# A change to a kernel

A Trainium2 kernel in raw Bass. Each change is traced through the code before it is run; then its result is given, and at the end why.

## The inputs

From the reference program:

~~~python
kernel_name = 'mk_adaln_attn_ffn_d2_seqx_r8_f1a274'
~~~

The reference program's inputs, by name, type and shape:

~~~text
x: float32 [4, 256, 256]
fside_BxSxS_0: float32 [4, 256, 256]
cond_512: float32 [4, 64]
L0_cond_w: float32 [256]
L0_cond_u: float32 [256]
L0_attn_Wq: float32 [256, 256]
L0_attn_Wk: float32 [256, 256]
L0_attn_Wv: float32 [256, 256]
L0_attn_Wo: float32 [256, 256]
L0_cond2_w: float32 [256]
L0_cond2_u: float32 [256]
L0_ffn_w1: float32 [1024, 256]
L0_ffn_g1: float32 [256]
L0_ffn_w2: float32 [1024, 256]
L0_ffn_g2: float32 [256]
L0_ffn_w3: float32 [256, 1024]
L0_ffn_g3: float32 [1024]
L1_cond_w: float32 [256]
L1_cond_u: float32 [256]
L1_attn_in_proj_w: float32 [1344, 256]
L1_attn_conv_w: float32 [768, 4]
L1_attn_conv_b: float32 [768]
L1_attn_dt_bias: float32 [64]
L1_attn_A_log: float32 [64]
L1_attn_D: float32 [64]
L1_attn_norm_w: float32 [512]
L1_attn_out_proj_w: float32 [256, 512]
L1_cond2_w: float32 [256]
L1_cond2_u: float32 [256]
L1_ffn_w_gate: float32 [8, 256]
L1_ffn_w1: float32 [8, 704, 256]
L1_ffn_w2: float32 [8, 256, 704]
L1_ffn_w3: float32 [8, 704, 256]
~~~

## The kernel

This version passes the check below. Parts that the changes do not touch are left out, as marked.

~~~python
import concourse.bass as bass
from concourse import mybir
from contextlib import ExitStack
from math import exp
P = 128
B, T, D = 4, 256, 256
N = B * T
CT = D // P
NT = N // P
HALF = 512
NCH = N // HALF
NH, HD = 16, 16
# ... lines 13 to 22 left out
NE, FF = 8, 704
UNIT = P // 2
NU = 2 * (N * 2 // P + NE // 2)
# ... lines 26 to 42 left out
def build(nc, a, arow, ypair, out):
    F = mybir.dt.float32
    BF = mybir.dt.bfloat16
# ... lines 46 to 50 left out
    with ExitStack() as ctx:
# ... lines 52 to 62 left out
        xT = sb("xT", [P, CT, N])
        A = sb("A", [P, CT, N])
        R = sb("R", [P, 4, NCH, CT * HALF])
# ... lines 66 to 75 left out
        iota = sb("iota", [P, NE])
# ... lines 77 to 90 left out
        wgate = sb("wgate", [P, CT, NE])
# ... lines 92 to 117 left out
        qT, kT = [by_half(13), R[:, 0].rearrange("p c (a n) -> p c a n", a=CT)], by_half(15)
# ... lines 119 to 123 left out
        pt_mid = [R[:, 3, c] for c in range(NCH)]
# ... lines 125 to 149 left out
        sg = R[:, 0:2].rearrange("p m c n -> p (m c n)").rearrange("p (i n) -> p i n", i=NT)
# ... lines 151 to 159 left out
        xw = [w.rearrange("p (c n) -> p c n", c=NC) for w in
              (arena[:, 16 * K + 512:18 * K + 512], R[:, 2].rearrange("p c n -> p (c n)"))]
# ... lines 162 to 180 left out
        xtok = A[:].rearrange("p a n -> p (a n)").rearrange("p (i n) -> p i n", i=NT)
# ... lines 182 to 190 left out
        hb = [R[:, 0].rearrange("p c n -> p (c n)")[:, 768 * i:768 * (i + 1)] for i in range(2)]
        spent_gate = R[:, 1].rearrange("p c n -> p (c n)")
        posoh = spent_gate[:, 0:512].bitcast(BF).rearrange("p (s i n) -> p s i n", s=2, i=NT)
# ... lines 194 to 198 left out
        again = sb("again", [P, 2 * NE])
        iop = sb("iop", [P, UNIT])
# ... lines 201 to 203 left out
        ub = sb("ub", [P, P], BF)
        oneb = sb("oneb", [P, P], BF)
        lg = sb("lg", [P, NT, NE])
        top = dmats[1][:, 512:512 + NT * NE].rearrange("p (i e) -> p i e", i=NT)
        tix = sb("tix", [P, NT, NE], U32)
        tixf = dmats[1][:, 576:576 + NT * NE].rearrange("p (i e) -> p i e", i=NT)
        oh = dmats[1][:, 384:384 + 2 * NT * NE].rearrange("p (s i e) -> p s i e", s=2, i=NT)
        mb = sb("mb", [P, NT, NE], BF)
        pick = dmats[1][:, 640:640 + 2 * NT * NE].rearrange("p (s i e) -> p s i e", s=2, i=NT)
        pick2 = dmats[1][:, 768:768 + 4 * NT * NE].rearrange("p (i l e) -> p i l e", i=2 * NT, l=2)
        rnk = sb("rnk", [P, 2, NT])
        pos = sb("pos", [P, 2, NT])
# ... lines 216 to 221 left out
        nunit = sb("nunit", [P, NE])
        fullodd, cum, etab = (sb(n, [P, 2, NE]) for n in ("fullodd", "cum", "etab"))
        ble = dmats[1][:, 0:FETCHES * 2 * NE].rearrange("p (b l e) -> p b l e", b=FETCHES, l=2)
# ... lines 225 to 231 left out
        PS = ctx.enter_context(nc.psum_tensor("PS", [P, 8, HALF], F))
        PSB = PS[:, :, :].rearrange("p b n -> p (b n)")
        def bank(i, n=HALF):
            return PS[:, i, 0:n]
# ... lines 236 to 243 left out
        NAMES = """dve_self act_self pool_self pe_cond act_cond dve_fmin act_euk dve_fc dve_den act_guess dve_R dve_scan
            act_wabs act_ek pe_wsum dve_winv act_tanh dve_tern act_exw act_atanh dve_ln act_sg dve_A pe_q pe_k pe_v
            act_q dve_k dve_v pe_sc dve_max act_exp pe_pt act_pt pe_z dve_zn pe_wo dve_x pe_at act_atok dve_xq pe_h
            act_sw dve_h act_ss3 pool_z3 dve_scale3 act_y3 dve_hq pe_hqt pe_o act_o pe_ot pe_gate act_gate pe_xbc
            act_cv dve_cv act_xc pe_dt dve_dtx act_sp2 dve_dt pe_tok dve_tok pool_stp pe_seg act_seg pool_m pe_yd
            pe_yo dve_hg act_opw pe_op pe_lg dve_mask pe_rank dve_tab pe_xtok act_xtok pe_xbt act_xbt act_si dve_hb
# ... lines 250 to 252 left out
        S = {n: sem(n) for n in NAMES}
        def chained(eng, own):
            count = {}
            def done(ins, name=own):
                count[name] = count.get(name, 0) + 1
                ins.then_inc(S[name], 1)
                eng.wait_ge(S[name], count[name])
# ... lines 260 to 264 left out
        def _(sp):
# ... lines 266 to 272 left out
            load(xT[:], a["xT"], "x")
            for w, n in enumerate(("w1T", "w2T", "w3T")):
                load(R[:, 1 + w].rearrange("p c n -> p (c n)"), a[n], "ffn")
# ... lines 276 to 281 left out
            for n, m in (("inproj", inproj), ("outproj", outproj), ("convw", convw), ("convb", convb), ("dtb", dtb),
                         ("alog", alog), ("dskip", dskip), ("normw", normw), ("wgate", wgate), ("gtf", gtf), ("lef", lef),
                         ("cmask", cmask)):
                load(m[:], a[n], "ssd")
            for n, m in (("uiota", uiota), ("within_of", within_of), ("again", again), ("iop", iop), ("pcol", pcol),
# ... lines 287 to 298 left out
            for n in range(FETCHES):
# ... lines 300 to 304 left out
                e = sp.value_load(tab[0:1, n:n + 1], min_val=0, max_val=NE - 1)
# ... lines 306 to 317 left out
        def _(pool):
# ... lines 319 to 328 left out
            def roots(c):
                t = slice(4 * c, 4 * c + 4)
                pool.wait_ge(S["dve_msq"], c + 1)
                pool.tensor_tensor(root[:, t], msq[:, t], half[:].broadcast_to([P, 4]), ALU.pow).then_inc(S["pool_root"], 1)
                done(pool.tensor_tensor(rms1[:, t], msq[:, t], mhalf[:].broadcast_to([P, 4]), ALU.pow))
            def out_scales(c):
                t, four = slice(4 * c, 4 * c + 4), [P, 4, 2]
                pool.wait_ge(S["dve_den"], 8 + c + 1)
                done(pool.tensor_tensor(oscale[:, t, :], den[:, t, :], rms1[:, t].unsqueeze(2).broadcast_to(four), ALU.mult))
                pool.tensor_tensor(oscale[:, t, :], oscale[:, t, :], wat[:, 0:2].unsqueeze(1).broadcast_to(four), ALU.mult)\
# ... lines 339 to 344 left out
            def roots3(p):
                t = slice(2 * p, 2 * p + 2)
                pool.wait_ge(S["act_ss3"], 2 * p + 2)
                done(pool.tensor_scalar(msq3[:, t], ss3[:, t], 1.0 / H, 1e-8, ALU.mult, ALU.add))
                pool.tensor_tensor(root3[:, t], msq3[:, t], half[:].broadcast_to([P, 2]), ALU.pow).then_inc(S["pool_root"], 1)
                done(pool.tensor_tensor(rms3[:, t], msq3[:, t], mhalf[:].broadcast_to([P, 2]), ALU.pow))
                done(pool.tensor_scalar(rms3[:, t], rms3[:, t], wat[:, 2:3], None, ALU.mult))
            def out_scales3(p):
                t = slice(2 * p, 2 * p + 2)
# ... lines 354 to 367 left out
            def steps(i):
                if i >= 2:
                    pool.wait_ge(S["pe_seg"], 4 * (i - 1))
                pool.tensor_tensor(stp[i % 2], dA[:, i, :].unsqueeze(2).broadcast_to([P, SH, Q]),
                                   step[:].unsqueeze(1).broadcast_to([P, SH, Q]), ALU.mult).then_inc(S["pool_stp"], 1)
            def masked_decay(i, half):
# ... lines 374 to 376 left out
                pool.tensor_tensor(part, part, gm[i % 2].unsqueeze(1).broadcast_to([P, 32, Q]), ALU.mult).then_inc(S["pool_m"], 1)
# ... lines 378 to 410 left out
        def _(act):
            done = chained(act, "act_self")
            sc = nc.scalar
            LN_EXP = "natural_log_exp_and_others"
            sc.preload_act_table(ACT.Sigmoid)
            act.wait_ge(S["pe_cond"], 1)
            sc.activation(tf[:], bank(7, B), ACT.Sigmoid).then_inc(S["act_cond"], 1)
            sc.preload_act_table_set(LN_EXP)
# ... lines 419 to 451 left out
            def bonus(i):
# ... lines 453 to 455 left out
                for ct in range(CT):
                    cols = slice(ct * HALF, (ct + 1) * HALF)
# ... lines 458 to 469 left out
            for w in range(3):
                done(sc.activation(A[:].rearrange("p a n -> p (a n)"), R[:, 1 + w].rearrange("p c n -> p (c n)"), ACT.Abs,
                                   accum_out=wabs[:, w:w + 1]), "act_wabs")
            def sigmoid_x(m, c):
                act.wait_ge(ld["x"], 16)
                if m:
                    act.wait_ge(S["dve_x"], [0, 4, X_ATT + 4, X_FFN + 4][m] + 4 * c)
                sc.activation(A[:, :, c * HALF:(c + 1) * HALF], xT[:, :, c * HALF:(c + 1) * HALF], ACT.Sigmoid)\
                    .then_inc(S["act_sg"], 1)
            sigmoid_x(0, 0)
            sigmoid_x(0, 1)
            act.wait_ge(S["dve_winv"], 1)
            for w in range(3):
                wv = R[:, 1 + w].rearrange("p c n -> p (c n)")
                sc.activation(wv, wv, ACT.Tanh, scale=winv[:, w:w + 1]).then_inc(S["act_tanh"], 1)
            sc.preload_act_table_set(LN_EXP)
# ... lines 486 to 532 left out
                if u:
                    pt_copy(u - 1)
                if u in (9, 10):
                    queries(1, u - 9, 5)
                if u % 2 and u >= 3:
                    turned_sums(u // 2 - 1)
                for n in PARTS[u]:
                    gate_part(n)
            sc.preload_act_table(ACT.Sigmoid)
            pt_copy(31)
            sigmoid_x(1, 0)
            turned_sums(15)
            sigmoid_x(1, 1)
            sc.preload_act_table(ACT.Silu)
# ... lines 547 to 552 stand in the diff
                    act.wait_ge(S["pe_h"], k + 1)
                    if k >= 2:
                        act.wait_ge(S["dve_h"], k - 1)
                    sc.activation(sw[k % 2], bank(2 * (k % 2)), ACT.Silu, scale=oscale[:, i, 0:1]).then_inc(S["act_sw"], 1)
            def squares(i):
                act.wait_ge(S["dve_h"], 2 * i + 2)
                done(sc.activation(sq3, hh[i % 2], ACT.Square, accum_out=ss3[:, i:i + 1]), "act_ss3")
            def scaled(i):
                act.wait_ge(S["dve_scale3"], i // 2 + 1)
                if i >= 2:
                    act.wait_ge(S["dve_hq"], i - 1)
                sc.activation(y3[i % 2], z3[i % 4], ACT.Identity, scale=iscale3[:, i:i + 1], bias=magic[:])\
                    .then_inc(S["act_y3"], 1)
            def out_rows(i):
# ... lines 567 to 572 left out
            for s in range(NT + 6):
# ... lines 574 to 579 left out
                if s == NT:
                    sc.preload_act_table(ACT.Sigmoid)
                if 0 <= s - 3 < NT:
                    scaled(s - 3)
                if s == 10:
                    sigmoid_x(2, 0)
            sigmoid_x(2, 1)
            act.wait_ge(ld["ssd"], 12 * 16)
            sc.preload_act_table_set(LN_EXP)
# ... lines 589 to 629 left out
            sc.preload_act_table_set(LN_EXP)
# ... lines 631 to 656 left out
            def inverse_root(i):
                act.wait_ge(S["pe_op"], i + 1)
                if i >= 2:
                    act.wait_ge(S["dve_x"], X_FFN + i - 1)
                done(sc.activation(rsb[i % 2], bank(3, P), ACT.Ln, scale=1.0 / DIN, bias=eps5[:]))
                sc.activation(rsb[i % 2], rsb[i % 2], ACT.Exp, scale=-0.5).then_inc(S["act_rs"], 1)
            for q in range(4):
                decays(0, q)
            by_chunk(0)
            for i in range(NT):
                state(i, 1)
                if i + 1 < NT:
                    decays(i + 1, 0)
                    decays(i + 1, 1)
                state(i, 2)
                state(i, 3)
                if i + 1 < NT:
                    decays(i + 1, 2)
                    decays(i + 1, 3)
                if i % 2 == 0:
# ... lines 677 to 688 stand in the diff
            def token_rows(c):
                act.wait_ge(S["pe_at"], c + 5)
                sc.activation(rows[:, 4 * c:4 * c + 4, :], PSB[:, (4 + 2 * c) * HALF:(6 + 2 * c) * HALF].rearrange("p (i n) -> p i n", i=4),
                              ACT.Copy).then_inc(S["act_atok"], 1)
            def token_x(c):
# ... lines 694 to 705 stand in the diff
            sc.activation(tokv[:].rearrange("p s i h v b -> p (s i h) v b")[:, :, 1, :], here[:].rearrange("p i (h b) -> p (i h) b", h=2),
                          ACT.Copy, scale=pcol[:]).then_inc(S["act_xtok"], 1)
            sc.preload_act_table(ACT.Silu)
            def turned_block(b):
                act.wait_ge(S["pe_xbt"], b + 1)
                if b >= 2:
                    act.wait_ge(S["pe_up"], 3 * (b - 1))
                sc.activation(xbT[b % 2].rearrange("p k n -> p (k n)"), bank(6, 256), ACT.Copy).then_inc(S["act_xbt"], 1)
            def silu_block(s):
                kind, u, w = STEPS[s][0], 3 * (s % 2), sl[s % 2]
                if s >= 2:
                    if STEPS[s - 2][0] == "whole":
                        act.wait_ge(S["dve_hb"], s - 1)
                    else:
                        act.wait_ge(S["pe_ht"], TURNED[s - 2])
                m = UNIT if kind == "one" else P
# ... lines 722 to 751 left out
        def _(dve):
# ... lines 753 to 761 left out
            done(v.tensor_tensor(dec[:], ew[:].unsqueeze(3).broadcast_to([P, 4, CT, B]),
                                 hf[:].unsqueeze(1).unsqueeze(1).broadcast_to([P, 4, CT, B]), ALU.mult), "dve_dec")
# ... lines 764 to 772 left out
            def inputs(c):
                bs = slice(c * B // NCH, (c + 1) * B // NCH)
                done(v.tensor_tensor(tiles(fc[:, c, :]), tiles(fT[:, c, :]),
                                     cb[:, bs].unsqueeze(1).unsqueeze(3).broadcast_to([P, CT, B // NCH, T]), ALU.mult))
                dve.wait_ge(S["act_ek"], c + 1)
                done(v.tensor_tensor(ekv[:, c, :], ek[:, c, :], fc[:, c, :], ALU.mult), "dve_fc")
            def gate_step(i, k):
# ... lines 780 to 801 left out
                if k == 6:
                    done(v.scalar_tensor_tensor(R[:, m, c, :], nf, -1.0, df, ALU.mult, ALU.mult), "dve_R")
            def gate(m, c):
                dve.wait_ge(S["act_sg"], 2 * m + c + 1)
                a_ = A[:, :, c * HALF:(c + 1) * HALF]
                done(v.tensor_tensor(a_, a_, R[:, m, c, :].rearrange("p (a n) -> p a n", a=CT), ALU.mult), "dve_A")
# ... lines 808 to 829 left out
            gate(0, 0)
# ... lines 831 to 833 left out
            def ternary(w):
                dve.wait_ge(S["act_tanh"], w + 1)
                done(v.tensor_scalar(wter[:, w, :], R[:, 1 + w].rearrange("p c n -> p (c n)"), MAGIC, MAGIC,
# ... lines 837 to 840 left out
            done(v.tensor_scalar(ub[:], negmask[:], 0.0, None, ALU.is_lt))
            done(v.tensor_copy(oneb[:], ones[:]))
# ... lines 843 to 846 left out
            def add_attention(i):
                dve.wait_ge(S["pe_wo"], i + 1)
                sl = xT[:, :, i * P:(i + 1) * P]
                done(v.tensor_tensor(sl, sl, PS[:, 7, 0:256].rearrange("p (a n) -> p a n", a=CT), ALU.add), "dve_x")
# ... lines 851 to 864 left out
            def gate_part(n):
# ... lines 866 to 868 left out
                if n == 3:
                    gate(0, 1)
# ... lines 871 to 894 left out
            def add_x(psum, mt, ch, name):
                sl = xT[:, mt, ch * HALF:(ch + 1) * HALF]
# ... lines 897 to 902 left out
            gate(1, 0)
            gate(1, 1)
# ... lines 905 to 912 left out
            def denominators(c):
                t = slice(4 * c, 4 * c + 4)
                dve.wait_ge(S["pool_root"], c + 1)
                done(v.scalar_tensor_tensor(den[:, t, :], root[:, t].unsqueeze(2).broadcast_to([P, 4, 2]), 1e-4, peak[:, t, :],
                                            ALU.mult, ALU.max), "dve_den")
                done(v.reciprocal(iden[:, t, :], den[:, t, :]), "dve_iden")
            def quantised(c):
                cols = slice(c * HALF, (c + 1) * HALF)
                dve.wait_ge(S["pe_rows"], c + 1)
                for l in range(2):
                    for ct in range(CT):
                        done(v.scalar_tensor_tensor(yq[l][:, ct, :], A[:, ct, cols], g127[:, ct, l:l + 1],
# ... lines 925 to 936 left out
            def add_tok(i):
                dve.wait_ge(S["pe_ot"], i + 1)
                sl = xT[:, :, i * P:(i + 1) * P]
                done(v.tensor_tensor(sl, sl, PS[:, 7, 0:256].rearrange("p (a n) -> p a n", a=2), ALU.add), "dve_x")
# ... lines 941 to 951 left out
            def scales3(p):
                t = slice(2 * p, 2 * p + 2)
# ... lines 954 to 968 left out
            for s in range(NT + 6):
# ... lines 970 to 981 left out
                if s == 11:
                    gate(2, 0)
            gate(2, 1)
# ... lines 985 to 989 left out
            done(v.tensor_tensor(dt, bank(0).rearrange("p (i h) -> p i h", i=NT),
                                 dtb[:].unsqueeze(1).broadcast_to([P, NT, SH]), ALU.add), "dve_dtx")
            dve.wait_ge(S["act_sp2"], 1)
            done(v.scalar_tensor_tensor(dt, dt, 0.0, ut.rearrange("p (i h) -> p i h", i=NT), ALU.max, ALU.add))
            done(v.tensor_tensor(dA, dt, anegb[:].unsqueeze(1).broadcast_to([P, NT, SH]), ALU.mult), "dve_dt")
# ... lines 995 to 1006 left out
            def per_head(w, m):
                return w.unsqueeze(2).broadcast_to([m, SH, SP_])
# ... lines 1009 to 1026 left out
            def gated(i):
# ... lines 1028 to 1033 left out
                done(v.tensor_tensor(u[:, :, 1:, :], yo[:, :, 1:, :],
                                     es[:, 1:, i, :].rearrange("p c h -> p h c").unsqueeze(3).broadcast_to(later), ALU.mult))
# ... lines 1036 to 1039 left out
                else:
                    full = [P, 16, NC, SP_]
                    done(v.tensor_tensor(vv4, chunked(bank(5)),
                                         est[:, :, i // 2, :].rearrange("p c h -> p h c").unsqueeze(3).broadcast_to(full), ALU.mult))
# ... lines 1044 to 1046 left out
            def add_out(i):
                dve.wait_ge(S["act_rs"], i + 1)
                t2 = t1.rearrange("p (a n) -> p a n", a=CT)
                done(v.tensor_tensor(t2, PS[:, 3, 256:512].rearrange("p (a n) -> p a n", a=CT),
                                     rsb[i % 2].unsqueeze(1).broadcast_to([P, CT, P]), ALU.mult))
                sl = xT[:, :, i * P:(i + 1) * P]
                done(v.tensor_tensor(sl, sl, t2, ALU.add), "dve_x")
            dve.wait_ge(S["act_xc"], 6)
            front(0)
            dve.wait_ge(S["act_gate"], NT)
            for i in range(NT):
                if i:
                    gated(i - 1)
                if i >= 2:
# ... lines 1061 to 1079 stand in the diff
                    done(v.tensor_tensor(oh[:, s, h, :], iota[:].unsqueeze(1).broadcast_to(b48),
# ... lines 1081 to 1103 stand in the diff
                done(v.tensor_scalar(full, full, MAGIC, MAGIC, ALU.add, ALU.subtract))
                done(v.scalar_tensor_tensor(odd, full, -2.0, nunit[:], ALU.mult, ALU.add))
                done(v.tensor_tensor_scan(cum[:].rearrange("p l e -> p (l e)"), again[:], fullodd[:].rearrange("p l e -> p (l e)"), 0.0,
                                          ALU.mult, ALU.add))
                each = [P, FETCHES, NE]
                for l in range(2):
                    done(v.tensor_tensor(ble[:, :, l, :], cum[:, l, :].unsqueeze(1).broadcast_to(each),
                                         within_of[:, l, :].unsqueeze(2).broadcast_to(each), ALU.is_le))
                done(v.tensor_reduce(tabf[:], ble[:].rearrange("p b l e -> p b (l e)"), X, ALU.add))
                done(v.tensor_copy(tabu[:], tabf[:]))
                done(v.tensor_scalar(tab[:], tabu[:], NE - 1, None, ALU.bitwise_and), "dve_tab")
                done(v.scalar_tensor_tensor(etab[:, 0, :], cum[:, 0, :], 2.0, nunit[:], ALU.mult, ALU.subtract))
                done(v.tensor_tensor(etab[:, 1, :], cum[:, 1, :], etab[:, 0, :], ALU.add))
                done(v.scalar_tensor_tensor(etab[:, 1, :], etab[:, 1, :], LASTU + 1.0, odd, ALU.subtract, ALU.mult))
            def tokens_of_blocks():
                each = [P, 2 * NT, NE]
                for l in range(2):
                    done(v.tensor_tensor(pick2[:, :, l, :], oh[:].rearrange("p s i e -> p (s i) e"),
                                         etab[:, l, :].unsqueeze(1).broadcast_to(each), ALU.mult))
                done(v.tensor_reduce(fromtab[:], pick2[:], X, ALU.add))
                q16 = quo[:].rearrange("p s i -> p (s i)")
                done(v.tensor_tensor(unit[:], fromtab[:, :, 0], q16, ALU.add))
                done(v.scalar_tensor_tensor(fromtab[:, :, 1], q16, 0.0, fromtab[:, :, 1], ALU.is_equal, ALU.mult))
                done(v.tensor_tensor(unit[:], unit[:], fromtab[:, :, 1], ALU.subtract))
                each = [P, 2 * NT, NU]
                done(v.tensor_tensor(here[:], uiota[:].unsqueeze(1).broadcast_to(each), unit[:].unsqueeze(2).broadcast_to(each),
                                     ALU.is_equal), "dve_tokv")
                each = [P, 2 * NT, BLK]
                for l in range(2):
                    done(v.tensor_tensor(tokv[:].rearrange("p s i h v b -> p (s i) h v b")[:, :, l, 0, :], here[:, :, BLK * l:BLK * l + BLK],
                                         tcol[:].rearrange("p s i -> p (s i)").unsqueeze(2).broadcast_to(each), ALU.mult), "dve_tokv")
                dve.wait_ge(S["pe_ids"], 1)
                done(v.tensor_copy(spare[:], PS[:, 0, 64 + BLK:64 + 2 * BLK]))
                done(v.scalar_tensor_tensor(idf[:], PS[:, 0, 64:64 + BLK], float(P), spare[:], ALU.mult, ALU.add))
# ... lines 1138 to 1152 stand in the diff
                h = hb[s % 2]
                if kind == "whole":
                    if s >= 2:
                        dve.wait_ge(S["pe_y"], s - 1)
                    dve.wait_ge(S["act_si"], 2 * s + 2)
                    done(v.tensor_tensor(h[:, 512:640], w[:, 512:640], PS[:, u + 1, 256:384], ALU.mult))
                    done(v.tensor_tensor(h[0:64, 640:768], PS[64:128, u + 1, 128:256], w[0:64, 640:768], ALU.mult))
                    dve.wait_ge(S["pe_up"], 3 * s + 3)
                    done(v.tensor_tensor(h[:, 0:512], w[:, 0:512], bank(u + 2), ALU.mult), "dve_hb")
                elif kind == "two":
                    dve.wait_ge(S["act_si"], 2 * s + 2)
                    done(v.tensor_tensor(w[:, 512:640], w[:, 512:640], PS[:, u + 1, 128:256], ALU.mult))
                    done(v.tensor_tensor(w[:, 640:704], w[:, 640:704], PS[:, u + 1, 320:384], ALU.mult))
                    dve.wait_ge(S["pe_up"], 3 * s + 3)
# ... lines 1167 to 1171 left out
            def turned_hidden(s):
# ... lines 1173 to 1179 left out
                else:
                    done(v.tensor_copy(h[:, 0:640].rearrange("p (f n) -> p f n", f=5)[:, :, 0:UNIT],
                                       bank(u, 5 * UNIT).rearrange("p (f n) -> p f n", f=5)))
                    done(v.tensor_copy(h[0:64, 640:640 + UNIT], PS[0:64, u, 5 * UNIT:6 * UNIT]), "dve_ht")
# ... lines 1184 to 1190 left out
            for q in range(4):
# ... lines 1192 to 1195 left out
                two = slice(2 * q, 2 * q + 2)
                done(v.tensor_tensor(xtok[:, two, :], xtok[:, two, :], yw[:, two, :], ALU.add), "dve_out")
        @block.tensor
        def _(pe):
            mm = nc.tensor.matmul
            def acc(dst, pairs, name=None):
                for n, (l, r) in enumerate(pairs):
                    last = mm(dst, l, r, start=(n == 0), stop=(n == len(pairs) - 1))
                if name:
                    last.then_inc(S[name], 1)
                return last
            pe.wait_ge(ld["small"], 64)
            acc(bank(7, B), [(ones[0:64, :], condT[:, :])], "pe_cond")
            pe.wait_ge(S["act_wabs"], 3)
            acc(bank(6, 3), [(ones[:], wabs[:])], "pe_wsum")
            pe.wait_ge(ld["attn"], 48)
            pe.wait_ge(ld["const"], 6 * 16)
            def query_or_key(ch, mt, qk, b):
                acc(bank(b), [(wqkv[:, qk, kt, mt * P:(mt + 1) * P], A[:, kt, ch * HALF:(ch + 1) * HALF]) for kt in range(CT)],
                    "pe_q" if qk == 0 else "pe_k")
            def value(i, dst):
                acc(dst, [(A[:, kt, i * P:(i + 1) * P], wqkv[:, 2, kt, :]) for kt in range(CT)], "pe_v")
            pe.wait_ge(S["dve_A"], 1)
# ... lines 1219 to 1225 left out
            def second_half(u):
                if u == 9:
                    pe.wait_ge(S["dve_A"], 2)
# ... lines 1229 to 1246 left out
            def scores(u):
# ... lines 1248 to 1256 left out
                for j in (0, 2, 1, 3):
                    r = 32 * (2 * (g % 2) + j // 2)
                    mm(PS[:, 2 * (u % 2) + j // 2, (j % 2) * 256:(j % 2) * 256 + n], qT[j % 2][r:r + 32, ch, ct, t:t + P],
                       kT[r:r + 32, ch, ct, (b % 2) * T:(b % 2) * T + n], start=(j % 2 == 0), stop=False)
                for j in range(2):
                    o = PS[:, 2 * (u % 2) + j, :].rearrange("p (e s) -> p e s", e=2)[:, :, tt * P:n]
                    last = mm(o, identb[:], negmask[:].unsqueeze(1).broadcast_to([P, 2, P]), start=False, stop=True)
                last.then_inc(S["pe_sc"], 1)
            def turn(u):
                tt = (u // 4) % 2
                pe.wait_ge(S["act_exp"], 4 * (u + 1))
                if u >= 1:
                    pe.wait_ge(S["act_pt"], u)
                if u == 12:
                    pe.wait_ge(S["dve_k"], 4)
                if u == 20:
                    pe.wait_ge(S["dve_v"], 8)
                for j in range(4):
                    for k in range(tt + 1):
                        c = (j * (tt + 1) + k) * P
                        last = nc.tensor.transpose(PSB[:, 4 * HALF + c:4 * HALF + c + P],
                                                   pr[u % 2][:, j, k * P:(k + 1) * P], ident[:])
                last.then_inc(S["pe_pt"], 1)
            def values(u):
# ... lines 1281 to 1286 left out
                if u % 2 == 0 and p >= 2:
                    pe.wait_ge(S["dve_zn"], p - 1)
                    if p % 2:
                        pe.wait_ge(S["dve_x"], p // 2)
                o = 128 * (u % 2)
                for k in range(tt + 1):
                    for j in range(4):
                        last = mm(PS[32 * j:32 * j + 32, 6 + p % 2, o:o + P], vv[:, 2 * b + k, 4 * g + j, :],
                                  pt(u)[:, (j * (tt + 1) + k) * P:(j * (tt + 1) + k + 1) * P], start=(k == 0), stop=(k == tt))
                last.then_inc(S["pe_z"], 1)
                if u % 2:
                    pe.wait_ge(S["dve_rinv"], p + 1)
                    for h in range(8):
                        j, o = h % 4, 256 + 128 * (h // 4)
                        last = mm(PS[32 * j:32 * j + 32, 6 + p % 2, o:o + P], rinv[:, p % 2, h:h + 1].broadcast_to([P, VW]), ident[:],
                                  start=True, stop=True)
                    last.then_inc(S["pe_r"], 1)
            def project(i):
                pe.wait_ge(S["dve_zn"], 2 * i + 2)
                for mt in range(CT):
                    last = acc(PS[:, 7, mt * P:(mt + 1) * P],
# ... lines 1308 to 1314 left out
            for u in range(34):
                if u + 1 < 32:
                    scores(u + 1)
                if 1 <= u < 33:
                    turn(u - 1)
# ... lines 1320 to 1325 left out
            def turn_in(p):
                pe.wait_ge(S["pool_diag"], 1)
                pe.wait_ge(S["dve_A"], 3 + p // 2)
                if p == 3:
                    pe.wait_ge(S["dve_peak"], 1)
                for i in (2 * p, 2 * p + 1):
                    o = bank(PEAK_BANK[p] + i % 2).rearrange("p (l a n) -> p a l n", l=2, a=CT)
                    for ct in range(CT):
                        last = mm(o[:, ct], A[:, ct, i * P:(i + 1) * P], diagg[:, ct], start=True, stop=True)
                last.then_inc(S["pe_at"], 1)
            def square_sums(c):
                pe.wait_ge(S["act_sq"], c + 1)
                for i in range(4):
                    last = acc(PS[:, 4 + 3 * c, i:i + 1], [(sqf[c][:, ct, i * P:(i + 1) * P], ones[:, 0:1]) for ct in range(CT)])
                last.then_inc(S["pe_ss"], 1)
            def scale_rows(c):
                pe.wait_ge(S["dve_iden"], c + 1)
                pe.wait_ge(S["dve_peak"], c + 2)
                for l in range(2):
                    for i in range(4):
                        last = mm(PS[:, ROWS_BANK[c] + l, i * P:(i + 1) * P],
                                  iden[:, 4 * c + i, l:l + 1].broadcast_to([P, P]), ident[:], start=True, stop=True)
                last.then_inc(S["pe_rows"], 1)
            def hidden(i):
                pe.wait_ge(S["dve_xq"], 2 * (i // 4) + 2)
                for k in (2 * i, 2 * i + 1):
                    if k >= 2:
                        pe.wait_ge(S["dve_h"], k - 1)
                    for l in range(2):
                        last = acc(bank(2 * (k % 2) + l),
# ... lines 1356 to 1366 left out
            def down(i):
# ... lines 1368 to 1370 left out
                acc(bank(4, D), [(hqT[i % 2][:, k, :], wter[:, 2, k * D:(k + 1) * D]) for k in range(HT)],
                    "pe_o")
            def turn_out(i):
                pe.wait_ge(S["act_o"], i + 1)
                if i:
                    pe.wait_ge(S["dve_x"], X_ATT + i)
# ... lines 1377 to 1379 left out
            def steps_in(ch):
                pe.wait_ge(ld["ssd"], 12 * 16)
                pe.wait_ge(S["dve_A"], 5 + ch)
                for i in range(4 * ch, 4 * ch + 4):
                    acc(PS[:, 0, i * SH:(i + 1) * SH], [(A[:, kt, i * P:(i + 1) * P], inproj[:, kt, PROJ - SH:PROJ])
                                                        for kt in range(CT)], "pe_dt")
            def conv_half(n, ch):
                c0 = DIN + XBC_ORDER[n] * P
                acc(bank(XBC_BANK[n] + ch), [(inproj[:, kt, c0:c0 + P], A[:, kt, ch * HALF:(ch + 1) * HALF]) for kt in range(CT)],
# ... lines 1389 to 1411 left out
            pe.wait_ge(S["dve_A"], 6)
# ... lines 1413 to 1416 left out
            def chunk_of(i, c):
                return slice(i * P + c * Q, i * P + (c + 1) * Q)
            def column(l):
                return slice(Q * l, Q * l + Q)
            def decay_sum(n):
# ... lines 1422 to 1424 left out
                if n < NC:
                    m = Q * (n + 1)
                    last = acc(PS[0:m, b, :], [(gtf[0:m, 0:m], dA[0:m].rearrange("p i h -> p (i h)"))])
                else:
                    w, odd = (tri, 0) if n == NC else (lef, 1)
                    k = NT * 16 >> odd
                    for c in range(NC):
                        for l in range(XT):
                            last = acc(PS[column(l), b, c * k:(c + 1) * k],
                                       [(w[:, c * Q:(c + 1) * Q], dA[:, odd::1 + odd, 16 * l:16 * l + 16])])
                last.then_inc(S["pe_w"], 1)
            def gate_in(i):
# ... lines 1437 to 1441 left out
                for c in range(NC):
                    for kt in range(CT):
                        for l in range(XT):
                            last = mm(o[column(l), :, c, :], A[:, kt, chunk_of(i, c)], inproj[:, kt, l * P:(l + 1) * P],
                                      start=(kt == 0), stop=(kt == CT - 1))
# ... lines 1447 to 1460 left out
            def tokens(i):
# ... lines 1462 to 1464 left out
                if i >= 3:
                    pe.wait_ge(S["act_hgt"], i - 2)
                    pe.wait_ge(S["dve_x"], X_FFN + i - 2)
                tok = slice(i * P, (i + 1) * P)
# ... lines 1469 to 1471 left out
                for c in range(NC):
                    last = acc(PS[column(c), 3, P:P + Q], [(xc[:, 4, chunk_of(i, c)], xc[:, 5, chunk_of(i, c)])])
                last.then_inc(S["pe_tok"], 1)
            def segments(i, q):
# ... lines 1476 to 1480 left out
                acc(bank(q % 2), [(ugt[:], stp[i % 2][:, 16 * q:16 * q + 16, :].rearrange("p h t -> p (h t)"))], "pe_seg")
            def state(i, c):
# ... lines 1483 to 1496 left out
                acc(bank(4 + (c - 1) % 2), [(btok[i % 2][0:m, :], xw[i % 2][0:m, c - 1, :])], "pe_s")
            def within(i):
# ... lines 1499 to 1503 left out
                for c in range(NC):
                    for l in range(XT):
                        mm(o[column(l), :, c, :], xc[:, l, chunk_of(i, c)], diag[:, l, :], start=(c == 0), stop=False)
                pe.wait_ge(S["act_xbd"], i + 1)
                pe.wait_ge(S["pool_m"], 2 * i + 2)
                for h in range(16):
                    for l in range(XT):
                        last = mm(PS[column(l), 6, h * Q:(h + 1) * Q], lm[i % 2][:, 16 * l + h, :],
                                  xbd[i % 2][:, 16 * l + h].rearrange("p c q -> p (c q)"), start=False, stop=(h == 15))
                last.then_inc(S["pe_yd"], 1)
            def between(i):
                pe.wait_ge(S["act_s"], SBEF[i] + 3)
                o = bank(7).rearrange("p (h c q) -> p h c q", h=16, c=NC)
                for c in range(1, NC):
                    for l in range(XT):
                        last = acc(o[column(l), :, c, :], [(xc[:, 5, chunk_of(i, c)], sst[:, c - 1, l * P:(l + 1) * P])])
                if i % 2:
                    o = bank(5).rearrange("p (h c q) -> p h c q", h=16, c=NC)
                    for c in range(NC):
                        for l in range(XT):
                            last = acc(o[column(l), :, c, :], [(xc[:, 5, chunk_of(i, c)], sst[:, NC - 1, l * P:(l + 1) * P])])
                last.then_inc(S["pe_yo"], 1)
            def turn(i):
                pe.wait_ge(S["dve_hg"], i + 1)
                pe.wait_ge(S["dve_xw"], min(i + 3, NT))
                for c in range(NC):
                    last = nc.tensor.transpose(PS[:, 2, c * P:(c + 1) * P], hg[i % 2][:, c * P:(c + 1) * P], ident[:])
                last.then_inc(S["pe_t"], 1)
            def output(i):
                pe.wait_ge(S["act_hgt"], i + 1)
                pe.wait_ge(S["dve_tok"], min(i + 3, NT))
                if i >= NT - 2:
                    pe.wait_ge(S["dve_x"], X_FFN + i)
                if i == 0:
                    pe.wait_ge(S["act_opw"], XT)
                acc(PS[:, 3, 0:P], [(ones[:], sqT[i % 2][:, l * P:(l + 1) * P]) for l in range(XT)])
                for mt in range(CT):
                    last = acc(PS[:, 3, 256 + mt * P:256 + (mt + 1) * P],
                               [(outproj[:, l, mt * P:(mt + 1) * P], hgT[i % 2][:, l * P:(l + 1) * P]) for l in range(XT)])
                last.then_inc(S["pe_op"], 1)
# ... lines 1544 to 1547 left out
            for i in range(NT):
                state(i, 1)
                if i + 1 < NT:
                    segments(i + 1, 0)
                    segments(i + 1, 1)
                    tokens(i + 1)
                state(i, 2)
                state(i, 3)
                if i + 1 < NT:
                    segments(i + 1, 2)
                    segments(i + 1, 3)
                if i % 2 == 0:
                    state(i, 4)
                within(i)
                if i:
                    turn(i - 1)
# ... lines 1564 to 1587 stand in the diff
                pe.wait_ge(S["dve_tokv"], 3)
                for n in range(2 * NT):
                    for h in range(2):
                        last = mm(PS[UNIT * h:UNIT * h + UNIT, 0, 64:64 + 2 * BLK], posoh[:, n // NT, n % NT, :],
                                  tokv[:, n // NT, n % NT, h].rearrange("p v b -> p (v b)"), start=(n == 0), stop=(n == 2 * NT - 1))
                last.then_inc(S["pe_ids"], 1)
            def token_x(c):
                for i in range(4):
                    for ct in range(CT):
# ... lines 1597 to 1611 stand in the diff
            token_x(1)
            block_tokens()
            def turn_block(b):
                pe.wait_ge(ld_xin[b % XR], 16 * (b // XR + 1))
                if b:
                    pe.wait_ge(S["act_xbt"], b)
                else:
                    pe.wait_ge(S["act_xtok"], 2)
                for k in range(CT):
                    last = nc.tensor.transpose(PS[:, 6, k * P:(k + 1) * P], xin[:, b % XR, k * P:(k + 1) * P], ident[:])
                last.then_inc(S["pe_xbt"], 1)
            def whole_up(s, part):
                w, u = ring[:, FETCH[s] % RING, :], 3 * (s % 2)
                x = xbT[s % 2]
                for n, t in enumerate(((0, 1, 2, 3), (4, 10, 9), (5, 6, 7, 8))[part]):
                    last = acc(PS[:, u + part, n * P:(n + 1) * P], [(w[:, k * UPW + t * P:k * UPW + (t + 1) * P], x[:, k, :])
                                                                     for k in range(CT)])
                last.then_inc(S["pe_up"], 1)
            def two_up(s, part):
                u, x = 3 * (s % 2), xbT[s % 2]
                for o, c0, n in (((0, 0, 512),), ((0, 512, 128), (128, 1152, 256)), ((0, 640, 512),))[part]:
                    for k in range(CT):
                        for h in range(2):
                            w = ring[:, (FETCH[s] + h) % RING, k * UPW + c0:k * UPW + c0 + n]
                            last = mm(PS[UNIT * h:UNIT * h + UNIT, u + part, o:o + n], x[:, k, UNIT * h:UNIT * h + UNIT], w,
                                      start=(k == 0), stop=(k == CT - 1))
                last.then_inc(S["pe_up"], 1)
            def one_up(s, part):
                u, x = 3 * (s % 2), xbT[s % 2]
                for o, c0, c1, n in (((0, 0, 640, 512),), ((0, 512, 1152, 128), (128, 1280, 1344, 64)))[part]:
                    for k in range(CT):
                        for h in range(2):
                            c = k * UPW + (c0, c1)[h]
                            last = mm(PS[UNIT * h:UNIT * h + UNIT, u + part, o:o + n], x[:, k, 0:UNIT], ring[:, FETCH[s] % RING, c:c + n],
# ... lines 1646 to 1665 left out
            def turn_hidden(s):
                u, w = 3 * (s % 2), sl[s % 2]
                pe.wait_ge(S["dve_hb"], s + 1)
                m = UNIT if STEPS[s][0] == "one" else P
# ... lines 1670 to 1674 left out
            def down_block(s):
# ... lines 1676 to 1688 left out
                if kind == "whole":
                    last = acc(bank(7, D), [(h[:, f * P:(f + 1) * P], down(FETCH[s])[:, f, :]) for f in range(FT)])
                else:
                    for f in range(FT):
                        for l in range(2 if kind == "two" else 1):
                            c = f * P + UNIT * l
                            last = mm(PS[UNIT * l:UNIT * l + UNIT, 7, 0:D], h[:, c:c + UNIT], down(FETCH[s] + l)[:, f, :],
# ... lines 1696 to 1701 left out
                up_block(s, 1)
                if s and STEPS[s - 1][0] != "whole":
                    turn_hidden(s - 1)
                up_block(s, 2)
                if s + 1 < BLK:
                    turn_block(s + 1)
                if s:
                    down_block(s - 1)
            down_block(BLK - 1)
XBC_BANK = (2, 4, 6, 2, 4, 6)
XBC_ORDER = (4, 5, 0, 1, 2, 3)
SBEF = (0, 4, 7, 11, 14, 18, 21, 25)
FRAME = 5
TWICE = (6, 15, 24)
# ... lines 1716 to 1721 stand in the diff
def arrange(x):
    import numpy as np
    f4 = np.float32
    def kt(w):
        return np.ascontiguousarray(w.reshape(-1, P, w.shape[-1]).transpose(1, 0, 2))
    def pv(v):
        return np.ascontiguousarray(v.reshape(-1, P).T)
    def rows(v):
        return np.ascontiguousarray(np.broadcast_to(v, (P,) + v.shape))
    o = {}
    o["xT"] = kt(x["x"].reshape(N, D).T)
    o["fT"] = kt(x["fside_BxSxS_0"].reshape(N, D).T).reshape(P, CT, NCH, HALF).transpose(0, 2, 1, 3).reshape(P, NCH, -1)
    o["condT"] = np.ascontiguousarray(x["cond_512"].T)
    mods = ("L0_cond", "L0_cond2", "L1_cond", "L1_cond2")
    o["wu"] = np.ascontiguousarray(np.stack([np.stack([pv(x[m + "_w"]), pv(x[m + "_u"])], 1) for m in mods], 1))
    o["wqkv"] = np.stack([kt(x["L0_attn_" + n].T) for n in ("Wq", "Wk", "Wv")], 1)
# ... lines 1738 to 1740 left out
    o["w1T"] = kt(x["L0_ffn_w1"].T).reshape(P, -1)
    o["w2T"] = kt(x["L0_ffn_w2"].T).reshape(P, -1)
    o["w3T"] = kt(x["L0_ffn_w3"].T).reshape(P, -1)
# ... lines 1744 to 1746 left out
    o["inproj"] = kt(w.T)
    o["outproj"] = kt(x["L1_attn_out_proj_w"].T)
    o["convw"] = kt(x["L1_attn_conv_w"])
# ... lines 1750 to 1754 left out
    o["wgate"] = kt(x["L1_ffn_w_gate"].T)
    def up(w):
        return w.transpose(0, 2, 1).reshape(NE, CT, P, FF)
    w1, w3 = up(x["L1_ffn_w1"]), up(x["L1_ffn_w3"])
    full = FF // P * P
    both = np.concatenate([w1[..., :full], w3[..., :full], w1[..., full:], w3[..., full:]], 3)
    dn = np.zeros((NE, FT * P, D), f4)
    dn[:, :FF] = x["L1_ffn_w2"].transpose(0, 2, 1)
    o["moe"] = np.concatenate([both.transpose(0, 2, 1, 3).reshape(NE, P, CT * UPW),
                               dn.reshape(NE, FT, P, D).transpose(0, 2, 1, 3).reshape(NE, P, FT * D)], 2)
    o["uiota"] = rows(np.arange(NU).reshape(BLK, 2).T.reshape(-1).astype(f4))
    o["within_of"] = rows(np.array([[u // 2 for u in UNIT_OF],
                                    [LASTU - u if u >= LASTU + 1 - NE else NE for u in UNIT_OF]], dtype=f4))
    o["again"] = rows((np.arange(2 * NE) != NE).astype(f4))
    o["iop"] = rows(np.arange(UNIT, dtype=f4))
# ... lines 1770 to 1785 left out
    o["iota"] = rows(np.arange(NE, dtype=f4))
# ... lines 1787 to 1804 left out
~~~

## The check

Each version is built for the chip and then run in the instruction-level simulator with its race detector on. The run must end, and the outputs must be finite and agree with the reference within bounds. A version can fail by a data race, a semaphore race, a deadlock, NaN or inf, wrong values, a read of memory that it has not written, or a refusal by the build. The simulator fills memory that was never written with NaN and refuses most reads of bytes that still belong to an earlier tile.

## Change 1, to the kernel above

~~~diff
--- before.py
+++ after.py
@@ -547,6 +547,10 @@
             for c in range(2):
                 act.wait_ge(S["dve_A"], 3 + c)
                 sc.activation(sqf[c], A[:, :, c * HALF:(c + 1) * HALF], ACT.Square).then_inc(S["act_sq"], 1)
+            def sigmoid_tiles(g):
+                lo, hi = ROUTE[g]
+                act.wait_ge(S["dve_x"], X_FFN + hi)
+                sc.activation(A[:, :, lo * P:hi * P], xT[:, :, lo * P:hi * P], ACT.Sigmoid).then_inc(S["act_sg"], 1)
             def silu(i):
                 act.wait_ge(S["pool_osc"], i // 4 + 1)
                 for k in (2 * i, 2 * i + 1):
@@ -677,12 +681,15 @@
                     state(i, 4)
                 if i + 1 < NT:
                     by_chunk(i + 1)
+                else:
+                    sigmoid_tiles(1)
+                    sc.preload_act_table_set(LN_EXP)
                 if i:
                     turned(i - 1)
+                    if i == NT - 2:
+                        sigmoid_tiles(0)
+                        sc.preload_act_table_set(LN_EXP)
                     inverse_root(i - 1)
-                if i == NT - 2:
-                    sigmoid_x(3, 0)
-                    sc.preload_act_table_set(LN_EXP)
             turned(NT - 1)
             inverse_root(NT - 1)
             sc.preload_act_table(ACT.Sigmoid)
@@ -694,12 +701,12 @@
                 act.wait_ge(S["pe_xtok"], c + 1)
                 sc.activation(xtok[:, 4 * c:4 * c + 4, :], PSB[:, (4 + 2 * c) * HALF:(6 + 2 * c) * HALF].rearrange("p (i n) -> p i n", i=4),
                               ACT.Copy).then_inc(S["act_xtok"], 1)
+            sigmoid_tiles(2)
             token_rows(0)
-            sigmoid_x(3, 1)
             token_rows(1)
             token_x(0)
             token_x(1)
-            act.wait_ge(S["dve_mask"], 2)
+            act.wait_ge(S["dve_mask"], 3)
             sc.activation(wt[:, 0, :], delta[:], ACT.Sigmoid)
             sc.activation(wt[:, 1, :], delta[:], ACT.Sigmoid, scale=-1.0).then_inc(S["act_xtok"], 1)
             act.wait_ge(S["dve_tokv"], 1)
@@ -1061,19 +1068,26 @@
                     add_out(i - 2)
                 if i + 1 < NT:
                     front(i + 1)
-            gate(3, 0)
+            def gate_tiles(g):
+                lo, hi = ROUTE[g]
+                dve.wait_ge(S["act_sg"], 7 + g)
+                a_ = A[:, :, lo * P:hi * P]
+                r_ = R[:, 3, lo // 4].rearrange("p (a n) -> p a n", a=CT)[:, :, lo % 4 * P:((hi - 1) % 4 + 1) * P]
+                done(v.tensor_tensor(a_, a_, r_, ALU.mult), "dve_A")
+            gate_tiles(0)
+            gate_tiles(1)
             gated(NT - 1)
             add_out(NT - 2)
-            b48 = [P, 4, NE]
-            def top_values(c):
-                h = slice(4 * c, 4 * c + 4)
-                dve.wait_ge(S["pe_lg"], 4 * (c + 1))
-                done(v.tensor_copy(lg[:, h, :], bank(c, 4 * NE).rearrange("p (i e) -> p i e", i=4)))
-                for i in range(4 * c, 4 * c + 4):
+            def top_values(g):
+                lo, hi = ROUTE[g]
+                dve.wait_ge(S["pe_lg"], (6, 2, 8)[g])
+                done(v.tensor_copy(lg[:, lo:hi, :], PS[:, 0, NE * lo:NE * hi].rearrange("p (i e) -> p i e", e=NE)))
+                for i in range(lo, hi):
                     done(v.max(top[:, i, :], lg[:, i, :]))
-            def top_two(c):
-                h = slice(4 * c, 4 * c + 4)
-                for i in range(4 * c, 4 * c + 4):
+            def top_two(g):
+                lo, hi = ROUTE[g]
+                h, b48 = slice(lo, hi), [P, hi - lo, NE]
+                for i in range(lo, hi):
                     done(v.max_index(tix[:, i, :], top[:, i, :], lg[:, i, :]))
                 done(v.tensor_copy(tixf[:, h, 0:2], tix[:, h, 0:2]))
                 for s in range(2):
@@ -1081,23 +1095,27 @@
                                          tixf[:, h, s:s + 1].broadcast_to(b48), ALU.is_equal))
                 done(v.tensor_tensor(delta[:, h], top[:, h, 0], top[:, h, 1], ALU.subtract))
                 done(v.tensor_tensor(mb[:, h, :], oh[:, 0, h, :], oh[:, 1, h, :], ALU.add), "dve_mask")
-            def places(c):
-                h = slice(4 * c, 4 * c + 4)
+            def places(g):
+                lo, hi = ROUTE[g]
+                h = slice(lo, hi)
                 dve.wait_ge(ld["route"], 7 * 16)
-                dve.wait_ge(S["pe_rank"], 2 * c + 1)
+                dve.wait_ge(S["pe_rank"], (1, 2, 4)[g])
                 for s in range(2):
-                    done(v.tensor_tensor(pick[:, s, h, :], bank(c, 4 * NE).rearrange("p (i e) -> p i e", i=4), oh[:, s, h, :], ALU.mult))
+                    done(v.tensor_tensor(pick[:, s, h, :], PS[:, 0, NE * lo:NE * hi].rearrange("p (i e) -> p i e", e=NE), oh[:, s, h, :],
+                                         ALU.mult))
                 done(v.tensor_reduce(rnk[:, :, h], pick[:, :, h, :], X, ALU.add))
                 done(v.tensor_scalar(quo[:, :, h], rnk[:, :, h], 1.0 / UNIT, -31.5 / UNIT, ALU.mult, ALU.add))
                 done(v.tensor_scalar(quo[:, :, h], quo[:, :, h], MAGIC, MAGIC, ALU.add, ALU.subtract))
                 done(v.scalar_tensor_tensor(pos[:, :, h], quo[:, :, h], -float(UNIT), rnk[:, :, h], ALU.mult, ALU.add))
-                four = [P, 4, UNIT]
+            def place_rows(g):
+                lo, hi = ROUTE[g]
+                h, some = slice(lo, hi), [P, hi - lo, UNIT]
                 for s in range(2):
-                    done(v.tensor_tensor(posoh[:, s, h, :], iop[:].unsqueeze(1).broadcast_to(four),
-                                         pos[:, s, h].unsqueeze(2).broadcast_to(four), ALU.is_equal))
+                    done(v.tensor_tensor(posoh[:, s, h, :], iop[:].unsqueeze(1).broadcast_to(some),
+                                         pos[:, s, h].unsqueeze(2).broadcast_to(some), ALU.is_equal))
             def blocks():
                 full, odd = fullodd[:, 0, :], fullodd[:, 1, :]
-                dve.wait_ge(S["pe_rank"], 2)
+                dve.wait_ge(S["pe_rank"], 3)
                 done(v.tensor_scalar(nunit[:], bank(2, NE), 1.0 / UNIT, 31.5 / UNIT, ALU.mult, ALU.add))
                 done(v.tensor_scalar(full, bank(2, NE), 1.0 / P, -0.5 / P, ALU.mult, ALU.add))
                 done(v.tensor_scalar(nunit[:], nunit[:], MAGIC, MAGIC, ALU.add, ALU.subtract))
@@ -1138,15 +1156,21 @@
                 done(v.scalar_tensor_tensor(spare[:], idf[:], 0.0, padrow[:], ALU.is_equal, ALU.mult))
                 done(v.scalar_tensor_tensor(oid[:], idf[:], float(OUT), spare[:], ALU.add, ALU.add))
                 done(v.tensor_scalar(gid[:], oid[:], N - 1, None, ALU.bitwise_and), "dve_gid")
+            top_values(1)
+            top_two(1)
             top_values(0)
             top_two(0)
             add_out(NT - 1)
-            gate(3, 1)
-            top_values(1)
-            top_two(1)
             places(0)
+            gate_tiles(2)
+            place_rows(0)
+            places(1)
+            top_values(2)
+            top_two(2)
+            place_rows(1)
             blocks()
-            places(1)
+            places(2)
+            place_rows(2)
             tokens_of_blocks()
             def hidden_block(s):
                 kind, u, w = STEPS[s][0], 3 * (s % 2), sl[s % 2]
@@ -1564,24 +1588,23 @@
                 between(i)
                 if i:
                     output(i - 1)
-            def logits(c):
-                pe.wait_ge(S["dve_A"], 7 + c)
-                for i in range(4 * c, 4 * c + 4):
-                    acc(PS[:, c, (i % 4) * NE:(i % 4 + 1) * NE], [(A[:, kt, i * P:(i + 1) * P], wgate[:, kt, :]) for kt in range(CT)], "pe_lg")
+            def logits(g):
+                pe.wait_ge(S["dve_A"], 7 + g)
+                for i in range(*ROUTE[g]):
+                    acc(PS[:, 0, i * NE:(i + 1) * NE], [(A[:, kt, i * P:(i + 1) * P], wgate[:, kt, :]) for kt in range(CT)], "pe_lg")
             def token_rows(c):
                 for i in range(4):
                     for ct in range(CT):
                         n = (4 + 2 * c) * HALF + i * D + ct * P
                         last = nc.tensor.transpose(PSB[:, n:n + P], A[:, ct, (4 * c + i) * P:(4 * c + i + 1) * P], ident[:])
                 last.then_inc(S["pe_at"], 1)
-            def ranks(c):
-                pe.wait_ge(S["dve_mask"], c + 1)
-                if c:
+            def ranks(g):
+                pe.wait_ge(S["dve_mask"], (2, 2, 3)[g])
+                if g == 2:
                     acc(bank(2, NE), [(oneb[:], mb[:, k, :]) for k in range(NT)], "pe_rank")
-                o = bank(c, 4 * NE).rearrange("p (i e) -> p i e", i=4)
-                for i in range(4):
-                    for k in range(4 * c + i + 1):
-                        last = mm(o[:, i, :], ub[:] if k == 4 * c + i else oneb[:], mb[:, k, :], start=(k == 0), stop=(k == 4 * c + i))
+                for i in range(*ROUTE[g]):
+                    for k in range(i + 1):
+                        last = mm(PS[:, 0, i * NE:(i + 1) * NE], ub[:] if k == i else oneb[:], mb[:, k, :], start=(k == 0), stop=(k == i))
                 last.then_inc(S["pe_rank"], 1)
             def block_tokens():
                 pe.wait_ge(S["act_xtok"], 4)
@@ -1597,15 +1620,16 @@
                         n = (4 + 2 * c) * HALF + i * D + ct * P
                         last = nc.tensor.transpose(PSB[:, n:n + P], xT[:, ct, (4 * c + i) * P:(4 * c + i + 1) * P], ident[:])
                 last.then_inc(S["pe_xtok"], 1)
+            logits(1)
+            turn(NT - 1)
             logits(0)
-            turn(NT - 1)
+            output(NT - 1)
             token_rows(0)
-            output(NT - 1)
             ranks(0)
-            logits(1)
-            pe.wait_ge(S["dve_x"], X_SSD)
+            ranks(1)
+            logits(2)
             token_rows(1)
-            ranks(1)
+            ranks(2)
             pe.wait_ge(S["act_atok"], 1)
             token_x(0)
             pe.wait_ge(S["act_atok"], 2)
@@ -1716,6 +1740,7 @@
 PARTS = [range(u + sum(k < u for k in TWICE), u + 1 + sum(k <= u for k in TWICE)) for u in range(32)]
 PEAK_BANK = (0, 2, 5, 0)
 ROWS_BANK = (2, 5)
+ROUTE = ((0, 4), (4, 6), (6, 8))
 X_ATT = NT
 X_FFN = X_ATT + NT
 X_SSD = X_FFN + NT
~~~

### Trace

1. The diff, hunk by hunk.
   - ACT `sigmoid_tiles(g)`: xT to A, waits `dve_x`, increments `act_sg`.
   - ACT loop: `sigmoid_tiles(1)` at i=7. `sigmoid_tiles(0)` at i=6, before `inverse_root(5)`.
   - ACT tail: `sigmoid_tiles(2)` before `token_rows(0)`. The `dve_mask` wait goes from 2 to 3.
   - DVE: `gate_tiles` on A and R[:, 3]. `top_values`, `top_two` and `places` work by group, `top_values` and `places` reading PS bank 0. `place_rows` is split off, and the call order changes.
   - PE: `logits` and `ranks` both write PS bank 0, columns 8i. Bank 2 is summed only at g=2. Tail order changes and the `X_SSD` wait is removed.
   - `ROUTE` = (0,4), (4,6), (6,8).

2. Shapes and slices.
   - `gate_tiles(0)`: `lo // 4` = 0, columns 0:512.
   - `gate_tiles(1)`: R[:, 3, 1], columns 0 to (5 % 4 + 1) * 128 = 256, against A 512:768.
   - `gate_tiles(2)`: columns 256:512, against A 768:1024. All widths match.
   - Bank 0 holds 8 * 8 = 64 fp32 columns. The ids start at column 64, so the byte ranges are disjoint.

3. Is `act_sg` right? Three earlier modules give 6. ACT order then gives 7 for group 0 (i=6), 8 for group 1 (i=7) and 9 for group 2. The DVE waits `7 + g` match, and DVE itself raises `dve_A` 7, 8, 9 in that order. These counts agree with `logits`.

4. Can ACT block at i=7? `sigmoid_tiles(1)` waits for `dve_x` = 16 + 6 = 22, which is `add_out(5)`. On DVE that follows `gated(6)` at i=7 and needs `act_rs` 6, from `inverse_root(5)` at ACT i=6. The PE work visible behind `gated(6)` is `within(6)` and `between(6)`, with `act_s` at 21 + 3 = 24; ACT's i=6 iteration issues its state calls before this point. `turn(5)`, which sits between them on PE, waits for `dve_xw` 8; the increment is in unprinted lines, and `front(7)` is called at DVE i=6. At i=6, `sigmoid_tiles(0)` waits for 20, `add_out(3)`, which needs only `inverse_root(3)` from ACT i=4. No cycle appears in the printed lines.

5. Can the tail block? DVE runs `gate_tiles(0)`, `gate_tiles(1)`, `gated(7)`, `add_out(6)`, `top_values(1)`. PE runs `logits(1)` (`dve_A` 8), `turn(7)` (`dve_hg` 8), `logits(0)`, then `output(7)` (`dve_x` 23, from `add_out(6)`). ACT's `inverse_root(7)` raises `act_rs` 8, DVE's `add_out(7)` gives `dve_x` 24, ACT's `sigmoid_tiles(2)` gives `act_sg` 9, and `gate_tiles(2)` gives `dve_A` 9. `places(0)` comes before that and needs `pe_rank` 1, which needs `dve_mask` 2, already raised by `top_two(0)`. The chain advances.

6. Removed `pe.wait_ge(S["dve_x"], X_SSD)`: does `token_x` still read finished xT? `logits(2)` waits for `dve_A` 9. That comes from a DVE instruction after the completed `add_out(7)`, whose `done` waits on its own increment. The removed wait is covered.

7. Counts for rank and mask. `top_two` order is 1, 0, 2, so mask 2 covers tiles 0 to 5, all that ranks(0) and ranks(1) read. `pe_rank` gets 1, 2, then 3 from the bank 2 sum and 4 from the group 2 ranks. `places` waits (1, 2, 4) and `blocks` waits 3, and both fit. `pe_lg` is 2 after group 1, 6 after group 0, 8 after group 2, matching (6, 2, 8). The ACT wait for mask 3 covers all of `delta`.

8. Is bank 0 free when `logits(1)` first writes it? `segments` used banks 0 and 1 through tile 7. ACT issued `decays(7, 3)` at i=6, before the `act_sg` 8 that leads to `dve_A` 8. Their printed order covers reuse. Bank 2 in ranks(2) is likewise after `output(7)`, which waited `act_hgt` 8. `token_rows(0)` now follows `output(7)`, so banks 4 and 5 are later than `dve_hg` 8 too.

9. With group results now sharing bank 0, does anything keep PE writes off it during DVE reads? The first pair is `top_values(1)`, which waits `pe_lg` 2 and then runs `tensor_copy(lg[:, 4:6, :], PS[:, 0, 32:48])`. PE, after `logits(1)`, runs `turn(7)` and then `logits(0)`, which waits only `dve_A` 7, long met. It writes PS[:, 0, 0:32]. The waits in `turn(7)` are `dve_hg` 8, raised by `gated(7)`, and `dve_xw` 8, already met at `turn(5)`, both before the copy in DVE order. In the other direction the copy needs only `pe_lg` 2, while the four tile results of `logits(0)` bring it to 3 through 6. Thus neither side orders the copy against `logits(0)`. The bytes differ, but the bank and all four quadrants are the same. The Trainium skill's PSUM page says a TensorE write and a VectorE read at once on one bank and quadrant raise a collision, even at disjoint columns.

10. Does timing part them? After `dve_hg` 8, DVE performs the two operations of `add_out(6)`, while PE performs the transposes of `turn(7)` and then eight matmuls. The spans are of like size. An overlap is plausible, and no semaphore forbids it.

11. Further pairs. ranks(1) follows ranks(0) with its `dve_mask` 2 wait already met, and writes columns 32:48. `places(0)` reads columns 0:32 twice once `pe_rank` is 1, and nothing orders those reads against ranks(1). `places(1)` reads columns 32:48 after `pe_rank` 2, while `logits(2)`, released by `dve_A` 9, writes columns 48:64; only `place_rows(0)` lies between on DVE, with no wait between engines. Before the change, groups had banks 0 and 1, so `places(0)` on bank 0 could run beside bank 1 or 2 work.

12. Are overwrites of the same bytes safe? ranks(0) and ranks(1) replace logits after mask 2, when both `lg` copies are complete. ranks(2) replaces columns 48:64 after mask 3. The ids write waits `dve_tokv` 3, later than every `places`. A matmul with `start` clears only written bits, and each earlier column group is finished, so no sums are lost. Data values hold if no collision occurs.

13. A and its token view: `token_x` on ACT writes `xtok` after `pe_xtok`, behind the PE reads in `logits(2)` and `token_rows(1)`, and behind `gate_tiles(2)`. `posoh` in R[:, 1] is written after `gated(7)` on DVE. Neither place adds a fault in the printed lines.

14. Weighing: semaphore totals, slices and progress hold. The fault met first is the unordered bank 0 pair, `logits(0)` writing against the `top_values(1)` copy, with two more such pairs behind it. Whether the check compares whole banks by order or only actual overlap in time leaves some doubt. The forecast is a data race of the bank conflict kind.

Verdict before the run: it fails with a data race (chance of passing: 27 in 100).

### Result

The version failed with a data race.

~~~text
PsumBankConflict: PSUM bank conflict (core 0): DVE READ(PS) and the earlier PE WRITE(PS) both use PSUM bank 0, partitions 0-31, and nothing orders them: the earlier instruction is PE instruction #2450 and engine DVE is only synchronized with PE instructions through #2438.
Prior Instruction I-6766 :  PE Matmult out=[dt.float32@PS_set+24:[[4096, 128], [1, 8]]] in=[dt.float32@wgate_set+8:[[16, 128], [1, 8]], dt.float32@A_set+1408:[[2048, 128], [1, 128]]] start_tensor_calc=False stop_tensor_calc=True tile_size=(128, 128) tile_position=(0, 0)  update:S[pe_lg]++1
Current Instruction I-3403 : DVE TensorCopy wait:S[pe_lg]>=2 out=[dt.float32@lg_set+32:[[64, 128], [1, 16]]] in=[dt.float32@PS_set+32:[[4096, 128], [1, 16]]]  update:S[dve_self]++1
~~~

## Trying a fix

Step 9 found it: the PE write at PS+24 is tile 3 of `logits(0)`, instruction #2450; the DVE copy at PS+32 waits `pe_lg` 2 and knows PE only through #2438. Step 11's pairs share the slip; `g % 2` gives group 1 bank 1.

~~~diff
--- before.py
+++ after.py
@@ -1082,5 +1082,5 @@
                 lo, hi = ROUTE[g]
                 dve.wait_ge(S["pe_lg"], (6, 2, 8)[g])
-                done(v.tensor_copy(lg[:, lo:hi, :], PS[:, 0, NE * lo:NE * hi].rearrange("p (i e) -> p i e", e=NE)))
+                done(v.tensor_copy(lg[:, lo:hi, :], PS[:, g % 2, NE * lo:NE * hi].rearrange("p (i e) -> p i e", e=NE)))
                 for i in range(lo, hi):
                     done(v.max(top[:, i, :], lg[:, i, :]))
@@ -1102,5 +1102,5 @@
                 dve.wait_ge(S["pe_rank"], (1, 2, 4)[g])
                 for s in range(2):
-                    done(v.tensor_tensor(pick[:, s, h, :], PS[:, 0, NE * lo:NE * hi].rearrange("p (i e) -> p i e", e=NE), oh[:, s, h, :],
+                    done(v.tensor_tensor(pick[:, s, h, :], PS[:, g % 2, NE * lo:NE * hi].rearrange("p (i e) -> p i e", e=NE), oh[:, s, h, :],
                                          ALU.mult))
                 done(v.tensor_reduce(rnk[:, :, h], pick[:, :, h, :], X, ALU.add))
@@ -1592,5 +1592,5 @@
                 pe.wait_ge(S["dve_A"], 7 + g)
                 for i in range(*ROUTE[g]):
-                    acc(PS[:, 0, i * NE:(i + 1) * NE], [(A[:, kt, i * P:(i + 1) * P], wgate[:, kt, :]) for kt in range(CT)], "pe_lg")
+                    acc(PS[:, g % 2, i * NE:(i + 1) * NE], [(A[:, kt, i * P:(i + 1) * P], wgate[:, kt, :]) for kt in range(CT)], "pe_lg")
             def token_rows(c):
                 for i in range(4):
@@ -1605,5 +1605,5 @@
                 for i in range(*ROUTE[g]):
                     for k in range(i + 1):
-                        last = mm(PS[:, 0, i * NE:(i + 1) * NE], ub[:] if k == i else oneb[:], mb[:, k, :], start=(k == 0), stop=(k == i))
+                        last = mm(PS[:, g % 2, i * NE:(i + 1) * NE], ub[:] if k == i else oneb[:], mb[:, k, :], start=(k == 0), stop=(k == i))
                 last.then_inc(S["pe_rank"], 1)
             def block_tokens():
~~~

Group 1 now has bank 1. Group 2 may reuse bank 0, because `dve_A` 9 follows `places(0)` on DVE; masks 2 and 3 order the rank writes after the logit copies. Bank 1's last printed readers, `decays(7, 1)` and `decays(7, 3)`, likely precede `act_sg` 8. No count or space changes. Remaining risk lies in left-out bank 1 users or another hidden fault; passing is favoured. Chance of passing: 85 in 100.

The patched version passed the check.

The pass confirms the four `g % 2` lines together; no hunk ran alone, and the patched version was not run on a chip. The patch cures the fault: no wait is added, and only the packing into one bank is given up. "Bank 1's last printed readers" goes too far: the calls of `decays` are printed, its body is left out, so that part was a guess that the run did not contradict.

## Why change 1 failed

The rule is bank and quadrant, not bytes. The Trainium skill's PSUM page gives a TensorE write and a VectorE read at once on one bank and quadrant as a collision even at disjoint columns, with mostly wrong data read. A run on a chip would meet the collision whenever the two overlap in time. Before the change, `bank(c, 4 * NE)` gave each half its own bank, 0 or 1.

The trace in hindsight. Step 9 decided it, and the message bears it out. The doubt in step 14, order or actual overlap, is settled by "nothing orders them".

Step 11's further pairs, `places(0)` with `ranks(1)` and `places(1)` with `logits(2)`, stand in the failing code, though no message names them. In the patched version each of these pairs is split over banks 0 and 1. Step 8 rested partly on the left-out body of `decays`, and the "like size" of spans in step 10 was a guess that the finding did not need.

To carry over. When a change packs more PSUM results into one bank, check that any two accesses by different engines to one bank and quadrant are ordered, one way or the other, even where the columns are disjoint. Here the `top_values(1)` copy was ordered neither before nor after the writes of `logits(0)`.
